# A change to a kernel

A Trainium2 kernel in raw Bass. Each change is traced through the code before it is run; then its result is given, and at the end why.

## The inputs

From the reference program:

~~~python
kernel_name = 'mk_prb_d1_jaxref_r4_09bffb'
_drawn_inputs = setup_inputs
def setup_inputs(seed: int=0):
    np.random.seed(seed)
    _w = jnp.asarray
    def _L0_attn_setup():
        import jax, jax.numpy as jnp
        import numpy as np
        import math
        N_EMBD = 512
        N_HEADS = 16
        HEAD_DIM = N_EMBD // N_HEADS
        CTX = 512
        def alibi_bias(seq_len: int, n_heads: int) -> jnp.ndarray:
            i = jnp.arange(seq_len)[:, None]
            j = jnp.arange(seq_len)[None, :]
            pos = jnp.where(j <= i, (j - i).astype(jnp.float32), 0.0)
            slopes = 2.0 ** (-8.0 / jnp.arange(1, n_heads + 1, dtype=jnp.float32))
            return slopes[:, None, None] * pos[None, :, :]
        def causal_mask(seq_len: int) -> jnp.ndarray:
            i = jnp.arange(seq_len)[:, None]
            j = jnp.arange(seq_len)[None, :]
            return jnp.where(j > i, -jnp.inf, 0.0).astype(jnp.float32)
        key = jax.random.key(seed)
        k_x, k_qkv, k_o = jax.random.split(key, 3)
        scale = 1.0 / math.sqrt(N_EMBD)
        x = jax.random.normal(k_x, (2, CTX, N_EMBD), dtype=jnp.float32)
        W_qkv = jax.random.normal(k_qkv, (N_EMBD, 3 * N_EMBD), dtype=jnp.float32) * scale
        W_o = jax.random.normal(k_o, (N_EMBD, N_EMBD), dtype=jnp.float32) * scale
        return {'x': x, 'W_qkv': W_qkv, 'W_o': W_o}
    _L0_attn_in = _L0_attn_setup()
    def _L0_ffn_setup():
        import jax, jax.numpy as jnp
        import numpy as np
        B, S, H, E = (4, 512, 512, 8)
        key = jax.random.key(seed)
        k_x, k_wg, k_w, k_b = jax.random.split(key, 4)
        x = jax.random.normal(k_x, (B, S, H), dtype=jnp.float32)
        wg = jax.random.normal(k_wg, (H, E), dtype=jnp.float32) * (1.0 / np.sqrt(H))
        W = jax.random.normal(k_w, (E, H, H), dtype=jnp.float32) * (1.0 / np.sqrt(H))
        b = jax.random.normal(k_b, (E, H), dtype=jnp.float32) * 0.01
        return {'x': x, 'wg': wg, 'W': W, 'b': b}
    _L0_ffn_in = _L0_ffn_setup()
    _d = {'L0_attn_x': _L0_attn_in['x'], 'L0_attn_W_qkv': _L0_attn_in['W_qkv'], 'L0_attn_W_o': _L0_attn_in['W_o'], 'L0_ffn_wg': _L0_ffn_in['wg'], 'L0_ffn_W': _L0_ffn_in['W'], 'L0_ffn_b': _L0_ffn_in['b']}
    _x0 = _d['L0_attn_x']
    _d['L0_attn_x'] = jax.random.normal(jax.random.fold_in(jax.random.key(seed), 1), (2, 2048, 512), dtype=_x0.dtype)
    del _x0
    return _d
def setup_inputs(seed=0):
    import zlib
    import numpy as np
    out = dict(_drawn_inputs(seed))
    spreads = {}
    factors = {'L0_ffn_b': 8.0}
    for name, (base, spread) in spreads.items():
        noise = np.random.default_rng([zlib.crc32(name.encode()), seed]).standard_normal(out[name].shape)
        drawn = base * np.exp(spread * noise) if base else spread * noise
        out[name] = jnp.asarray(drawn.astype(out[name].dtype))
    for name, factor in factors.items():
        out[name] = (out[name] * factor).astype(out[name].dtype)
    return out
~~~

## The kernel

This version passes the check below. Parts that the changes do not touch are left out, as marked.

~~~python
from contextlib import ExitStack
import numpy as np
import concourse.bass as bass
from concourse import mybir
from concourse.alu_op_type import AluOpType as ALU
F32 = mybir.dt.float32
F32R = mybir.dt.float32r
BF16 = mybir.dt.bfloat16
I32 = mybir.dt.int32
ACT = mybir.ActivationFunctionType
AX = mybir.AxisListType
P = 128
B, S, D = 2, 2048, 512
H, DH = 16, 32
E = 8
N = B * S
CH = 512
NCH = N // CH
TPC = CH // P
NT = N // P
KC = D // P
HG = P // DH
G = B * H // HG
GB = H // HG
QT = S // P
QC = S // CH
SLOT_TILES = NT + E - 1
SLOTS = (SLOT_TILES + 1) * P
Y_BUFS = 2
EPS = 1e-5
NEG = -1e30
SCALE = float(np.float32(1.0) / np.sqrt(np.float32(DH)))
SLOPES = [float(np.float32(2.0) ** (np.float32(-8.0) / np.float32(i))) for i in range(1, H + 1)]
ROW_ALIBI = 3 * DH
ROW_MAX = ROW_ALIBI + 2
ROWS = ROW_MAX + 2
ROUNDS = [(c, jb) for c in range(QC) for jb in range(TPC * (c + 1))]
NR = len(ROUNDS)
MAX_UNITS = [(i, kc, hh) for i in range(QT) for kc in range(i // TPC + 1) for hh in range(HG)]
NMU = len(MAX_UNITS)
NSU = NR * HG
S_BANKS, M_BANKS, P_SLOTS = 3, 3, 4
PAIR_OF = {}
# ... lines 44 to 46 left out
NPAIR = len(PAIR_OF) // 2
PAIR_LAST = {p: r for r, p in PAIR_OF.items()}
LAST_ROUND = [max(r for r, (cc, _) in enumerate(ROUNDS) if cc == c) for c in range(QC)]
UNIT, FOLD, TURN, SPLIT = "unit", "fold", "turn", "split"
OF_CHUNK = [[u for u, (i, _, _) in enumerate(MAX_UNITS) if i // TPC == c] for c in range(QC)]
def spread(events, rounds):
    n = len(rounds)
    return {r: events[len(events) * k // n:len(events) * (k + 1) // n] for k, r in enumerate(rounds)}
def units_of(dg, *chunks):
    return [(dg, UNIT, u) for c in chunks for u in OF_CHUNK[c]]
def plan(parts, chains):
    out = [[] for _ in range(NR)]
    for part in parts:
        for r, events in part.items():
            out[r] += events
    for dg, c, r in chains:
        out[r] = [(dg, FOLD, c), *out[r], (dg, TURN, c)]
        out[r + 1] = [(dg, SPLIT, c), *out[r + 1]]
    return out
AHEAD = 9
RATE = NMU // NR
STREAM = units_of(1, *range(QC))
EARLY = STREAM[:RATE * (NR - AHEAD)]
LATE = [(0, UNIT, u) for _, _, u in STREAM[RATE * (NR - AHEAD):]]
PLAN_MID = plan([spread(LATE, range(0, AHEAD)), spread(EARLY, range(AHEAD, NR))],
                [(0, 3, AHEAD), (1, 0, AHEAD + 4), (1, 1, AHEAD + 12), (1, 2, AHEAD + 24)])
PLAN_LAST = plan([spread(LATE, range(0, AHEAD))], [(0, 3, AHEAD)])
PLAN_BEFORE = [units_of(0, 0) + [(0, FOLD, 0)] + units_of(0, 1)[:8] + [(0, TURN, 0), (0, SPLIT, 0)] + units_of(0, 1)[8:]]
PLAN_FIRST = plan([spread(units_of(0, 2), range(0, 9)), spread(units_of(0, 3), range(9, 20)),
                   spread(EARLY, range(20, NR))],
                  [(0, 1, 0), (0, 2, 9), (0, 3, 20), (1, 0, 23), (1, 1, 28), (1, 2, 36)])
def max_banks(this, before, ahead):
    mine = [e for events in this for e in events if e[1] in (UNIT, TURN)]
    theirs = [e for events in before for e in events if e[1] in (UNIT, TURN)]
    out = {}
    for k, e in enumerate(mine):
        bank = (len(mine) - 1 - k) % M_BANKS
        last = None
        if k >= M_BANKS:
            last = mine[k - M_BANKS]
        elif theirs:
            dg, kind, n = theirs[len(theirs) - 1 - bank]
            last = (dg - ahead, kind, n)
        out[e] = bank, last
    return out
BANKS_BEFORE = max_banks(PLAN_BEFORE, [], 0)
BANKS_FIRST = max_banks(PLAN_FIRST, PLAN_BEFORE, 0)
BANKS_MID = max_banks(PLAN_MID, PLAN_MID, 1)
BANKS_LAST = max_banks(PLAN_LAST, PLAN_MID, 1)
def plan_of(g, last):
    if last:
        return PLAN_LAST, BANKS_LAST
    if isinstance(g, int) and g == 0:
        return PLAN_FIRST, BANKS_FIRST
    return PLAN_MID, BANKS_MID
LEAVE_AT = {(LAST_ROUND[c] + 1) % NR: ((LAST_ROUND[c] + 1) // NR, c) for c in range(QC)}
QUARTERS = 4
INVERT_AT = {(LAST_ROUND[c] + 2 + k) % NR: ((LAST_ROUND[c] + 2 + k) // NR, c, k)
             for c in range(QC) for k in range(QUARTERS)}
Y_BEFORE_PAIR = {min([p for p in range(NPAIR) if PAIR_LAST[p] > (LAST_ROUND[c] + 2 + QUARTERS) % NR] or [NPAIR]):
                 ((LAST_ROUND[c] + 2 + QUARTERS) // NR, c) for c in range(QC)}
class Memory:
    pass
def wait_past(eng, sem, count):
    if not isinstance(count, int) or count > 0:
        eng.wait_ge(sem, count)
def earlier_user(u, ring, per_group):
    if u >= ring:
        return 0, u - ring
    return 1, max(v for v in range(per_group) if v % ring == u % ring)
def prenorm_alibi_attention_plus_top1_experts(nc, x, w_qkv, w_o, w_g, w_e, b_e, out):
    m = Memory()
    m.x, m.out = x.rearrange("b s d -> (b s) d"), out.rearrange("b s d -> (b s) d")
    m.w_qkv, m.w_o, m.w_g, m.w_e, m.b_e = w_qkv, w_o, w_g, w_e, b_e
    m.q_hi_d = nc.dram_tensor("q_hi_d", [G, P, S], F32).ap()
    m.q_lo_d = nc.dram_tensor("q_lo_d", [G, P, S], F32).ap()
    m.k_hi_d = nc.dram_tensor("k_hi_d", [G, P, S], F32).ap()
    m.k_lo_d = nc.dram_tensor("k_lo_d", [G, P, S], F32).ap()
    m.v_d = nc.dram_tensor("v_d", [N, D], F32).ap()
    m.xn_d = nc.dram_tensor("xn_d", [N, D], F32).ap()
    m.y_d = nc.dram_tensor("y_d", [G, P, S], F32).ap()
    m.slot_x_d = nc.dram_tensor("slot_x_d", [SLOTS, D], F32).ap()
    m.slot_y_d = nc.dram_tensor("slot_y_d", [SLOT_TILES * P, D], F32).ap()
    m.k_rows_d = nc.dram_tensor("k_rows_d", [4, H, S], F32).ap()
    m.q_rows_d = nc.dram_tensor("q_rows_d", [6, HG, S], F32).ap()
    with ExitStack() as held:
        def sb(name, shape, dt):
            return held.enter_context(nc.sbuf_tensor(name, shape, dt))
        m.ident = sb("ident", [P, P], F32)
        m.ident_bf = sb("ident_bf", [P, P], BF16)
        m.mask_qk = sb("mask_qk", [P, P], BF16)
        m.mask_kq = sb("mask_kq", [P, P], BF16)
        m.ones = sb("ones", [P, DH], F32)
        m.slot = sb("slot", [P, NT], I32)
# ... lines 141 to 145 left out
        with ExitStack() as c:
            with nc.sbuf_tensor("w_nat", [P, 2, E, KC, D], F32) as m.w_nat:
                pass
            m.q_aug = c.enter_context(nc.sbuf_tensor("q_aug", [P, 2, HG, S], F32R))
            m.k_aug = c.enter_context(nc.sbuf_tensor("k_aug", [P, 2, HG, S], F32R))
            attend(nc, m)
            right = lambda n, s, d: held.enter_context(nc.sbuf_tensor(n, s, d, side="right"))
# ... lines 153 to 157 left out
def project_and_route(nc, m):
    NQK = 2 * D // P
    NG = NQK + TPC
    BANKS = 4
    AHEAD = 6
    NV = 12
    EIGHTS = P // H
    KEYS = S // EIGHTS
    ZEROED = 2
    with ExitStack() as c:
        sb = lambda n, s, d: c.enter_context(nc.sbuf_tensor(n, s, d))
        pb = lambda n, s, d: c.enter_context(nc.psum_tensor(n, s, d))
        sem = lambda n: c.enter_context(nc.semaphore(n))
# ... lines 171 to 260 left out
        def chunk_pairs(eng, body):
            body(0, 0, True)
            body(0, 1, True)
            with eng.Fori(1, NCH // 2 - 1) as i:
                body(i, 0, True)
                body(i, 1, True)
            body(NCH // 2 - 1, 0, True)
            body(NCH // 2 - 1, 1, False)
        with nc.Block() as block:
# ... lines 270 to 305 left out
            def _(pool):
# ... lines 307 to 350 left out
                pool.wait_ge(cols_loaded, 32)
                nc.gpsimd.tensor_scalar(key_f[:], key_all[:], passed_col[:, 0:1], None, ALU.subtract).then_inc(tables, 1)
                pool.wait_ge(tables, 7)
                nc.gpsimd.tensor_scalar(sk[:], key_f[:], slope_col[:, 0:1], None, ALU.mult).then_inc(tables, 1)
                pool.wait_ge(tables, 8)
                nc.gpsimd.tensor_copy(sk_hi[:], sk[:]).then_inc(tables, 1)
# ... lines 357 to 367 left out
                for n in range(0, SLOTS // P, ZEROED):
# ... lines 369 to 371 left out
                    pool.dma_start(slots[:, n:n + k, :], zero_f[:, 0:k * D].rearrange("p (n d) -> p n d", d=D)).then_inc(
                        zeros_stored, 16)
                pool.wait_ge(zeros_stored, 16 * len(range(0, SLOTS // P, ZEROED)))
                pool.wait_ge(rows_stored, 16 * 10)
            @block.vector
            def _(dve):
                def norm(ch, i, half):
# ... lines 379 to 386 left out
                    dve.wait_ge(var_done, v + 3)
                    nc.vector.tensor_scalar(mean[:], mean2[:], 0.5, None, ALU.mult).then_inc(var_done, 1)
                    nc.vector.tensor_tensor(diff_sq[:], diff[:], diff[:], ALU.mult).then_inc(var_done, 1)
                    dve.wait_ge(var_done, v + 5)
# ... lines 391 to 410 left out
                def low_parts(ch, half):
                    for k in range(KC):
                        dve.wait_ge(tr_hi_done, ch * KC + k + 1)
                        nc.vector.tensor_tensor(xT_lo[:, half, k], trans_ps[:, k % 2], xT_hi[:, half, k].bitcast(F32),
                                                ALU.subtract).then_inc(tr_lo_done, 1)
                steps = [0]
                def step(ins):
                    steps[0] += 1
                    ins.then_inc(step_done, 1)
                    dve.wait_ge(step_done, steps[0])
                def by_tile(a):
                    return a.unsqueeze(2).to_broadcast([P, NT, E])
                v = nc.vector
                def shift_logits():
                    dve.wait_ge(made, 6)
                    step(v.tensor_copy(rank_f[:], rank_i[:]))
                    step(v.tensor_copy(full_f[:], full_i[:]))
                    dve.wait_ge(logits_ready, 1)
                    step(v.tensor_copy(lg2[:], log_ps[:, :, E:2 * E]))
                    step(v.tensor_tensor(lg[:], log_ps[:, :, 0:E], lg2[:], ALU.add))
                    step(v.tensor_reduce(col[:], lg[:], AX.X, ALU.max))
                    v.tensor_tensor(lg[:], lg[:], by_tile(col[:]), ALU.subtract).then_inc(shifted, 1)
                def gates():
                    dve.wait_ge(exp_done, 1)
                    step(v.tensor_reduce(col[:], ex[:], AX.X, ALU.add))
                    step(v.reciprocal(rcp[:], col[:]))
                    step(v.tensor_tensor(probs[:], ex[:], by_tile(rcp[:]), ALU.mult))
                    step(v.tensor_reduce(m.gate[:], probs[:], AX.X, ALU.max))
                def first_of_largest():
                    step(v.tensor_tensor(cand[:], probs[:], by_tile(m.gate[:]), ALU.is_equal))
                    step(v.tensor_tensor(cand[:], cand[:], rank_f[:].unsqueeze(1).to_broadcast([P, NT, E]), ALU.mult))
                    step(v.tensor_reduce(col[:], cand[:], AX.X, ALU.max))
                    step(v.tensor_tensor(hot[:], cand[:], by_tile(col[:]), ALU.is_equal))
                    v.tensor_copy(hot_bf[:], hot[:]).then_inc(hot_ready, 1)
# ... lines 445 to 477 left out
                def route_before(e):
                    if e == 2:
                        shift_logits()
                    elif e == 4:
                        gates()
                    elif e == 5:
                        first_of_largest()
# ... lines 485 to 513 left out
            def _(act):
                def root_of(ch):
                    act.wait_ge(var_done, ch * NV + 7)
                    nc.scalar.activation(root[:], var_eps[:], ACT.Sqrt).then_inc(root_done, 1)
                def high_parts(ch, half):
                    for k in range(KC):
                        act.wait_ge(transposed, ch * KC + k + 1)
                        nc.scalar.activation(xT_hi[:, half, k], trans_ps[:, k % 2], ACT.Copy).then_inc(tr_hi_done, 1)
                def body(i, half, more):
# ... lines 523 to 528 left out
                    for e in range(NQK):
# ... lines 530 to 536 left out
                        nc.scalar.activation(st_hi[:, e % BANKS], group_ps[:, e % BANKS], ACT.Copy,
                                             scale=SCALE if e < NQK // 2 else 1.0).then_inc(copied, 1)
                    for a in range(TPC):
                        act.wait_ge(group_done, ch * NG + NQK + a + 1)
# ... lines 541 to 549 left out
            def _(pe):
                def transposes(ch, half):
                    pe.wait_ge(xn_done, (ch + 1) * TPC)
                    for k in range(KC):
                        wait_past(pe, tr_lo_done, ch * KC + k - 1)
                        for a in range(TPC):
                            last = nc.tensor.transpose(trans_ps[:, k % 2, a * P:(a + 1) * P],
                                                       xn[:, half, a, k * P:(k + 1) * P], m.ident[:])
                        last.then_inc(transposed, 1)
                def body(i, half, more):
# ... lines 560 to 567 left out
                    for n in range(NG):
# ... lines 569 to 575 left out
                        if n == NQK and not more:
                            pe.wait_ge(hot_ready, 1)
                            nc.tensor.matmul(rank_ps, tri[:], hot_bf[:], start=True, stop=True)
                            nc.tensor.matmul(total_ps, ones_bf[:], hot_bf[:], start=True, stop=True).then_inc(counted, 1)
                        if n == 0:
                            wait_past(pe, copied, ch * NG)
# ... lines 582 to 598 left out
def attend(nc, m):
    with ExitStack() as c:
        sb = lambda n, s, d: c.enter_context(nc.sbuf_tensor(n, s, d))
        pb = lambda n, s, d: c.enter_context(nc.psum_tensor(n, s, d))
        sem = lambda n: c.enter_context(nc.semaphore(n))
# ... lines 604 to 610 left out
        neg_max = sb("neg_max", [P, P], F32)
# ... lines 612 to 615 left out
        score_ps = pb("score_ps", [P, S_BANKS, CH], F32)
        max_ps = pb("max_ps", [P, M_BANKS, CH], F32)
        y_ps = pb("y_ps", [P, CH], F32)
        den_ps = pb("den_ps", [P, CH], F32)
        aug_loaded = [sem("aug_loaded0"), sem("aug_loaded1")]
# ... lines 621 to 624 left out
        max_scored, max_taken = sem("max_scored"), sem("max_taken")
        max_blank, folded, neg_done, max_turned, max_hi_done, max_lo_done = (
            sem("max_blank"), sem("folded"), sem("neg_done"), sem("max_turned"), sem("max_hi_done"), sem("max_lo_done"))
        bias_ready, scored, exp_done, pv_done, pair_added, pair_used = (
            sem("bias_ready"), sem("scored"), sem("probs_ready"), sem("pv_done"), sem("pair_added"), sem("pair_used"))
# ... lines 630 to 632 left out
        AUG = 16 * 8
        MAX_ROWS = 16 * (1 + 2 * HG)
        def groups(eng, step):
            step(0, 0, True, False)
            step(1, 1, False, False)
            with eng.Fori(1, G // 2 - 1) as i:
                step(2 * i, 0, False, False)
                step(2 * i + 1, 1, False, False)
            step(G - 2, 0, False, False)
            step(G - 1, 1, False, True)
        def base(eng, g, per_group):
            if isinstance(g, int):
                return g * per_group
            r = eng.alloc_register(f"base{nc.next_id()}")
            eng.reg_mov(r, g * per_group)
            return eng.snap(r, min_val=2 * per_group, max_val=G * per_group)
        with nc.Block() as block:
            @block.sync
            def _(sp):
                def load_qk(g, half, here, loaded):
                    gb = g % GB
                    for part, (kk, qq) in enumerate(((m.k_hi_d, m.q_hi_d), (m.k_lo_d, m.q_hi_d), (m.k_hi_d, m.q_lo_d))):
                        rows = slice(part * DH, (part + 1) * DH)
                        for aug, d in ((k_aug, kk), (q_aug, qq)):
                            sp.dma_start(aug[rows, half, :, here].bitcast(F32),
                                         d[g].rearrange("(h d) n -> d h n", d=DH)[:, :, here]).then_inc(loaded, 16)
                    sp.dma_start(k_aug[ROW_ALIBI:ROWS, half, :, here].bitcast(F32),
                                 m.k_rows_d.rearrange("r (g h) n -> g r h n", h=HG)[gb][:, :, here]).then_inc(loaded, 16)
                    sp.dma_start(q_aug[ROW_ALIBI:ROWS, half, :, here].bitcast(F32), m.q_rows_d[0:4, :, here]).then_inc(loaded, 16)
                def load(g, half):
                    wait_past(sp, pv_done, (g - 1) * NR)
                    if isinstance(g, int) and g == 1:
                        sp.wait_ge(slots_stored, 16 * NT)
                    if isinstance(g, int) and g == 0:
                        load_qk(g, half, slice(0, S // 2), first_loaded)
                        load_qk(g, half, slice(S // 2, S), aug_loaded[half])
                    else:
                        load_qk(g, half, slice(0, S), aug_loaded[half])
                    gb = g % GB
                    v_bg = m.v_d.rearrange("(b j p) (g e) -> b g p j e", b=B, p=P, e=P)
                    sp.dma_start(v_sb[:, half], v_bg[g // GB, gb]).then_inc(v_loaded[half], 16)
                def max_rows(g, cc, half):
                    n, here = g * QC + cc, slice(cc * CH, (cc + 1) * CH)
                    sp.wait_ge(max_lo_done, n + 1)
                    sp.dma_start(q_aug[ROW_ALIBI:ROW_MAX, half, :, here].bitcast(F32), m.q_rows_d[4:6, :, here]).then_inc(
                        max_rows_loaded[cc % 2], 16)
                    for row, part in ((ROW_MAX, max_hi), (ROW_MAX + 1, max_lo)):
                        for hh in range(HG):
                            sp.dma_start(q_aug[row:row + 1, half, hh, here].bitcast(F32),
                                         part[hh * TPC:(hh + 1) * TPC, cc % 2].bitcast(F32)).then_inc(max_rows_loaded[cc % 2], 16)
                def y_out(g, cc):
                    sp.wait_ge(y_done, g * QC + cc + 1)
                    sp.dma_start(m.y_d[g, :, cc * CH:(cc + 1) * CH], y_sb[:, cc % 2]).then_inc(y_stored[cc % 2], 16)
                def step(g, half, first, last):
                    if first:
                        max_rows(0, 1, 0)
# ... lines 689 to 691 left out
                    else:
                        sp.wait_ge(pv_done, g * NR)
                        for e in range(E):
                            sp.dma_start(m.w_nat[:, 1 - e // (E // 2), e % (E // 2)], m.w_e[e].rearrange("(k p) n -> p k n", p=P)).then_inc(
# ... lines 696 to 726 left out
            def _(pool):
                def bias_of(g, half):
                    wait_past(pool, exp_done, (g - 1) * NSU)
                    nc.gpsimd.tensor_copy(bias[:, half], m.alibi_bias[:, bass.ts(g % GB, HG * QT)]).then_inc(bias_ready, 1)
                bias_of(0, 0)
                xn_t = m.xn_d.rearrange("(n p) d -> p n d", p=P)
                pool.wait_ge(aug_loaded[0], AUG)
                for k, buffer in enumerate((q_aug, k_aug)):
                    rows_sb = buffer[:, 1].bitcast(F32).rearrange("p h (n d) -> p (h n) d", d=D)
                    pool.dma_start(rows_sb, xn_t[:, k * NT // 2:(k + 1) * NT // 2]).then_inc(xn_loaded[k], 16)
                for k, buffer in enumerate((q_aug, k_aug)):
                    rows_sb = buffer[:, 1].bitcast(F32).rearrange("p h (n d) -> p (h n) d", d=D)
                    pool.wait_ge(xn_loaded[k], 16)
                    for n in range(NT // 2):
                        t = k * NT // 2 + n
                        pool.indirect_dma_start(
                            m.slot_x_d, bass.IndirectOffsetOnAxis(ap=m.slot[:, t:t + 1], axis=0),
                            rows_sb[:, n], None).then_inc(slots_stored, 16)
                def normalise(g, cc):
                    n = g * QC + cc
                    pool.wait_ge(inverted, (n + 1) * QUARTERS)
                    nc.gpsimd.tensor_tensor(y_sb[:, cc % 2], y_sb[:, cc % 2], den_sb[:, cc % 2], ALU.mult).then_inc(y_done, 1)
                def step(g, half, first, last):
                    if not last:
                        bias_of(g + 1, 1 - half)
                    exps, used = base(pool, g, NSU), base(pool, g, NPAIR)
                    for p in range(NPAIR + 1):
# ... lines 754 to 763 left out
                        for hh in range(HG):
                            pool.wait_ge(exp_done, exps + (r1 * HG + hh + 1))
                            nc.gpsimd.tensor_tensor(pair_sum[:, p % 2, hh], probs[:, s0, hh], probs[:, s1, hh],
                                                    ALU.add).then_inc(pair_added, 1)
# ... lines 768 to 770 left out
            def _(dve):
                nc.vector.memset(neg_max[:], 0.0).then_inc(max_blank, 1)
                dve.wait_ge(max_blank, 1)
                part = part_max[:].rearrange("p (h i) k -> p h i k", h=HG)
                def take_max(u, bank, units):
                    i, kc, hh = MAX_UNITS[u]
                    w = min(CH, (i + 1) * P - kc * CH)
                    dve.wait_ge(max_scored, units + (u + 1))
                    nc.vector.tensor_reduce(part_max[:, hh * QT + i, kc:kc + 1], max_ps[:, bank, 0:w], AX.X,
                                            ALU.max).then_inc(max_taken, 1)
                def fold(g, cc, units):
                    n = g * QC + cc
                    dve.wait_ge(max_taken, units + (OF_CHUNK[cc][-1] + 1))
                    nc.vector.tensor_reduce(row_max[:].rearrange("p (h i) -> p h i", h=HG),
                                            part[:, :, cc * TPC:(cc + 1) * TPC, 0:cc + 1], AX.X, ALU.max).then_inc(folded, 1)
                    wait_past(dve, max_turned, n)
                    dve.wait_ge(folded, n + 1)
                    nc.vector.tensor_tensor(neg_max[:, 0:HG * TPC], m.max_shift[:, bass.ts(n % (GB * QC), HG * TPC)], row_max[:],
                                            ALU.subtract).then_inc(neg_done, 1)
                def low_rows(g, cc, bank):
                    dve.wait_ge(max_hi_done, g * QC + cc + 1)
                    nc.vector.tensor_tensor(max_lo[:, cc % 2], max_ps[0:HG * TPC, bank, 0:P], max_hi[:, cc % 2].bitcast(F32),
                                            ALU.subtract).then_inc(max_lo_done, 1)
                def maxima(events, banks, g, units):
                    for dg, kind, n in events:
                        if kind == UNIT:
                            take_max(n, banks[dg, kind, n][0], units[dg])
                        elif kind == FOLD:
                            fold(g + dg, n, units[dg])
                        elif kind == SPLIT:
                            low_rows(g + dg, n, banks[dg, TURN, n][0])
                def invert(g, cc, k):
                    dve.wait_ge(accs_left, 2 * (g * QC + cc + 1))
                    quarter = den_sb[:, cc % 2, bass.ts(k, CH // QUARTERS)]
                    nc.vector.reciprocal(quarter, quarter).then_inc(inverted, 1)
                def step(g, half, first, last):
                    events, banks = plan_of(g, last)
                    units = base(dve, g, NMU), None if last else base(dve, g + 1, NMU)
                    for r in range(NR):
                        maxima(events[r], banks, g, units)
                        if r in INVERT_AT:
                            back, cc, k = INVERT_AT[r]
                            if not (first and back):
                                invert(g - back, cc, k)
# ... lines 815 to 819 left out
            def _(act):
                def maxima(events, banks, g):
                    for dg, kind, n in events:
                        if kind == SPLIT:
                            act.wait_ge(max_turned, (g + dg) * QC + n + 1)
                            wait_past(act, max_rows_loaded[n % 2], MAX_ROWS * ((g + dg) * (QC // 2) + n // 2))
                            nc.scalar.activation(max_hi[:, n % 2], max_ps[0:HG * TPC, banks[dg, TURN, n][0], 0:P],
                                                 ACT.Copy).then_inc(max_hi_done, 1)
                def leave(g, cc):
                    act.wait_ge(pv_done, g * NR + LAST_ROUND[cc] + 1)
                    wait_past(act, y_stored[cc % 2], 16 * (g * (QC // 2) + cc // 2))
                    nc.scalar.activation(y_sb[:, cc % 2], y_ps[:], ACT.Copy).then_inc(accs_left, 1)
                    nc.scalar.activation(den_sb[:, cc % 2], den_ps[:], ACT.Copy).then_inc(accs_left, 1)
                def step(g, half, first, last):
                    events, banks = plan_of(g, last)
                    act.wait_ge(bias_ready, g + 1)
                    units, rounds, adds = base(act, g, NSU), base(act, g, NR), base(act, g, NPAIR * HG)
                    for r, (cc, jb) in enumerate(ROUNDS):
                        maxima(events[r], banks, g)
                        off = max(0, jb - TPC * cc) * P
                        back, e = earlier_user(r, P_SLOTS, NR)
                        if not (first and back):
                            act.wait_ge(pv_done, rounds + (e + 1 - back * NR))
                            if e in PAIR_OF:
                                act.wait_ge(pair_added, adds + ((PAIR_OF[e] + 1 - back * NPAIR) * HG))
                        dist = jb - TPC * cc + QT - TPC
                        for hh in range(HG):
                            act.wait_ge(scored, units + (r * HG + hh + 1))
                            nc.scalar.activation(probs[:, r % P_SLOTS, hh, off:CH],
                                                 score_ps[:, (r * HG + hh) % S_BANKS, off:CH], ACT.Exp,
                                                 bias=bias[:, half, hh * QT + dist:hh * QT + dist + 1]).then_inc(exp_done, 1)
                        if r in LEAVE_AT:
                            back, done = LEAVE_AT[r]
                            if not (first and back):
                                leave(g - back, done)
                maxima(PLAN_BEFORE[0], BANKS_BEFORE, 0)
                groups(act, step)
                leave(G - 1, QC - 1)
            @block.tensor
            def _(pe):
                def bank_free(event, g, taken):
                    if event:
                        dg, kind, n = event
                        if kind == UNIT:
                            pe.wait_ge(max_taken, taken[dg] + (n + 1))
                        else:
                            pe.wait_ge(max_lo_done, (g + dg) * QC + n + 1)
                def max_unit(half, u, bank):
                    i, kc, hh = MAX_UNITS[u]
                    w = min(CH, (i + 1) * P - kc * CH)
                    diag = kc == i // TPC
                    last = nc.tensor.matmul(max_ps[:, bank, 0:w], q_aug[0:ROW_MAX, half, hh, i * P:(i + 1) * P],
                                            k_aug[0:ROW_MAX, half, hh, kc * CH:kc * CH + w], start=True, stop=not diag)
                    if diag:
                        last = nc.tensor.matmul(max_ps[:, bank, w - P:w], m.ident_bf[:], m.mask_qk[:], start=False, stop=True)
                    last.then_inc(max_scored, 1)
                def maxima(events, banks, g, half, taken):
                    for dg, kind, n in events:
                        if (dg, kind, n) == (1, UNIT, 0):
                            pe.wait_ge(aug_loaded[1 - half], AUG * ((g + 1) // 2 + 1))
                        bank, earlier = banks[dg, kind, n]
                        bank_free(earlier, g, taken)
                        if kind == UNIT:
                            max_unit((half + dg) % 2, n, bank)
                        else:
                            pe.wait_ge(neg_done, (g + dg) * QC + n + 1)
                            nc.tensor.transpose(max_ps[:, bank, 0:P], neg_max[:], m.ident[:]).then_inc(max_turned, 1)
                def score_unit(half, r, hh, first, exps):
                    cc, jb = ROUNDS[r]
                    off = max(0, jb - TPC * cc) * P
                    diag = jb >= TPC * cc
                    u = r * HG + hh
                    back, e = earlier_user(u, S_BANKS, NSU)
                    if not (first and back):
                        pe.wait_ge(exp_done, exps + (e + 1 - back * NSU))
                    last = nc.tensor.matmul(score_ps[:, u % S_BANKS, off:CH], k_aug[0:ROWS, half, hh, jb * P:(jb + 1) * P],
                                            q_aug[0:ROWS, half, hh, cc * CH + off:(cc + 1) * CH], start=True, stop=not diag)
                    if diag:
                        last = nc.tensor.matmul(score_ps[:, u % S_BANKS, off:off + P], m.ident_bf[:], m.mask_kq[:],
                                                start=False, stop=True)
                    last.then_inc(scored, 1)
                def pair_product(p, start, adds):
                    for hh in range(HG):
                        pe.wait_ge(pair_added, adds + (p * HG + hh + 1))
                        last = nc.tensor.matmul(den_ps[hh * DH:(hh + 1) * DH, :], m.ones[:], pair_sum[:, p % 2, hh],
                                                start=start, stop=False)
                    last.then_inc(pair_used, 1)
                def value_products(g, half, r, exps, adds):
                    cc, jb = ROUNDS[r]
                    off = max(0, jb - TPC * cc) * P
                    final = r == LAST_ROUND[cc]
                    if jb == 0:
                        wait_past(pe, accs_left, 2 * (g * QC + cc))
                    pe.wait_ge(exp_done, exps + (r + 1) * HG)
                    if r - 2 in PAIR_LAST.values():
                        p = PAIR_OF[r - 2]
                        pair_product(p, ROUNDS[r - 2] == (cc, 1), adds)
                    if r not in PAIR_OF:
                        for hh in range(HG):
                            nc.tensor.matmul(den_ps[hh * DH:(hh + 1) * DH, off:CH], m.ones[:],
                                             probs[:, r % P_SLOTS, hh, off:CH], start=jb == 0, stop=final)
                    for hh in range(HG):
                        last = nc.tensor.matmul(y_ps[hh * DH:(hh + 1) * DH, off:CH],
                                                v_sb[:, half, jb, hh * DH:(hh + 1) * DH],
                                                probs[:, r % P_SLOTS, hh, off:CH], start=jb == 0, stop=final)
                    last.then_inc(pv_done, 1)
                def step(g, half, first, last):
                    if first:
                        pe.wait_ge(aug_loaded[0], AUG)
                    pe.wait_ge(v_loaded[half], 16 * (g // 2 + 1))
                    exps, adds = base(pe, g, NSU), base(pe, g, NPAIR * HG)
                    taken = base(pe, g, NMU), None if last else base(pe, g + 1, NMU)
                    plan, banks = plan_of(g, last)
                    for r in range(NR + 1):
                        events = [e for e in plan[r] if e[1] in (UNIT, TURN)] if r < NR else []
                        if r < NR and ROUNDS[r][1] == 0:
                            cc = ROUNDS[r][0]
                            pe.wait_ge(max_rows_loaded[cc % 2], MAX_ROWS * (g * (QC // 2) + cc // 2 + 1))
                        for hh in range(HG):
                            if r < NR:
                                score_unit(half, r, hh, first, exps)
                            maxima(events[len(events) * hh // HG:len(events) * (hh + 1) // HG], banks, g, half, taken)
                        if r:
                            value_products(g, half, r - 1, exps, adds)
                pe.wait_ge(first_loaded, AUG)
                maxima([e for e in PLAN_BEFORE[0] if e[1] in (UNIT, TURN)], BANKS_BEFORE, 0, 0, (0, None))
                groups(pe, step)
def run_experts(nc, m):
    with ExitStack() as c:
        sb = lambda n, s, d: c.enter_context(nc.sbuf_tensor(n, s, d))
        pb = lambda n, s, d: c.enter_context(nc.psum_tensor(n, s, d))
        sem = lambda n: c.enter_context(nc.semaphore(n))
        wT_hi, wT_lo = (t[:].rearrange("p a h n -> p (a h n)").rearrange("p (e k d) -> p e k d", e=E, k=KC)
                        for t in (m.q_aug, m.k_aug))
        w_nat = [m.w_nat[:, 1, e] for e in range(E // 2)] + [m.w_nat[:, 0, e] for e in range(E // 2)]
        w_order = [*range(E // 2, E), *range(E // 2)]
        bias_all = sb("bias_all", [P, E, D], F32)
        rows = sb("rows", [P, 2, D], F32)
        rT_hi = sb("rT_hi", [P, 2, KC, P], F32R)
        rT_lo = sb("rT_lo", [P, 2, KC, P], F32R)
        y_rows = sb("y_rows", [P, 2, D], F32)
        turn_ps = pb("turn_ps", [P, 8, D], F32)
        prod_ps = turn_ps[:, 2:4]
        b_loaded = sem("b_loaded")
        rows_loaded = [sem("rows_loaded0"), sem("rows_loaded1")]
        turned, hi_done, lo_done = sem("w_turned"), sem("w_hi_done2"), sem("w_lo_done2")
        r_turned, r_hi_done, r_lo_done = sem("r_turned"), sem("r_hi_done"), sem("r_lo_done")
# ... lines 967 to 970 left out
        NW = E * KC
        WO_AT = 1
        def is_tile(j, n):
            return isinstance(j, int) and j == n
        def tile_pairs(eng, body):
            body(0, 0, 0, True)
            body(1, 0, 1, True)
            with eng.Fori(1, SLOT_TILES // 2) as i:
                body(2 * i, i, 0, True)
                body(2 * i + 1, i, 1, True)
            body(SLOT_TILES - 1, SLOT_TILES // 2, 0, False)
        with nc.Block() as block:
            x_t = m.slot_x_d.rearrange("(n p) d -> n p d", p=P)
            y_t = m.slot_y_d.rearrange("(n p) d -> n p d", p=P)
            @block.sync
            def _(sp):
                sp.dma_start(bias_all[:], m.b_e.partition_broadcast(P)).then_inc(b_loaded, 16)
                sp.dma_start(rows[:, 0], x_t[0]).then_inc(rows_loaded[0], 16)
                sp.dma_start(rows[:, 1], x_t[1]).then_inc(rows_loaded[1], 16)
                def body(j, i, half, more):
                    if more:
                        sp.wait_ge(r_turned, j + 1)
                        sp.dma_start(rows[:, half], x_t[j + 2]).then_inc(rows_loaded[half], 16)
                tile_pairs(sp, body)
                sp.wait_ge(rows_loaded[1], 16 * (SLOT_TILES // 2 + 1))
# ... lines 996 to 999 left out
                def body(j, i, half, more):
                    pool.wait_ge(y_done, j + 1)
                    pool.dma_start(y_t[j], y_rows[:, half]).then_inc(y_stored[half], 16)
                    if is_tile(j, WO_AT):
                        pool.wait_ge(wo_lo_done, 1)
                        pool.dma_start(m.yT[:, 0], y_chunk(m, 0)).then_inc(y_loaded, 16)
# ... lines 1006 to 1014 left out
                def high_part(j, half):
                    act.wait_ge(r_turned, j + 1)
                    wait_past(act, prod_done, j - 1)
                    nc.scalar.activation(rT_hi[:, half], turn_ps[:, half].rearrange("p (k n) -> p k n", n=P),
                                         ACT.Copy).then_inc(r_hi_done, 1)
                def body(j, i, half, more):
                    if more:
                        high_part(j + 1, 1 - half)
                    if is_tile(j, WO_AT):
                        act.wait_ge(wo_loaded, 16)
                        nc.scalar.activation(m.wo_hi[:], m.yT[:, 0], ACT.Copy).then_inc(wo_hi_done, 1)
# ... lines 1026 to 1036 left out
                def low_part(j, half):
                    dve.wait_ge(r_hi_done, j + 1)
                    nc.vector.tensor_tensor(rT_lo[:, half], turn_ps[:, half].rearrange("p (k n) -> p k n", n=P),
                                            rT_hi[:, half].bitcast(F32), ALU.subtract).then_inc(r_lo_done, 1)
                def body(j, i, half, more):
                    if more:
                        low_part(j + 1, 1 - half)
                    e = dve.value_load(m.tile_expert[0:1, bass.ds(j, 1)], min_val=0, max_val=E - 1)
                    dve.wait_ge(prod_done, j + 1)
                    wait_past(dve, y_stored[half], 16 * i)
                    nc.vector.tensor_tensor(y_rows[:, half], prod_ps[:, half], bias_all[:, e], ALU.add).then_inc(y_done, 1)
                    if is_tile(j, WO_AT):
                        dve.wait_ge(wo_hi_done, 1)
                        nc.vector.tensor_tensor(m.wo_lo[:], m.yT[:, 0], m.wo_hi[:].bitcast(F32),
                                                ALU.subtract).then_inc(wo_lo_done, 1)
# ... lines 1052 to 1065 left out
                def turn_rows(j, i, half):
                    pe.wait_ge(rows_loaded[half], 16 * (i + 1))
                    wait_past(pe, r_lo_done, j - 1)
                    for k in range(KC):
                        last = nc.tensor.transpose(turn_ps[:, half, k * P:(k + 1) * P], rows[:, half, k * P:(k + 1) * P],
                                                   m.ident[:])
                    last.then_inc(r_turned, 1)
                def body(j, i, half, more):
                    if more:
                        turn_rows(j + 1, i + half, 1 - half)
                    e = pe.value_load(m.tile_expert[0:1, bass.ds(j, 1)], min_val=0, max_val=E - 1)
                    pe.wait_ge(r_lo_done, j + 1)
                    wait_past(pe, y_done, j - 1)
                    for k in range(KC):
                        for p, (r_part, w_part) in enumerate(((rT_hi, wT_hi), (rT_lo, wT_hi), (rT_hi, wT_lo))):
                            last = nc.tensor.matmul(prod_ps[:, half], r_part[:, half, k], w_part[:, e, k],
                                                    start=(k == 0 and p == 0), stop=(k == KC - 1 and p == 2))
                    last.then_inc(prod_done, 1)
                turn_rows(0, 0, 0)
                tile_pairs(pe, body)
def y_chunk(m, ch):
    return m.y_d.rearrange("(b g) p (c n) -> b c p g n", b=B, n=CH)[ch // QC, ch % QC]
def combine(nc, m):
    BUFS = 4
    with ExitStack() as c:
        sb = lambda n, s, d: c.enter_context(nc.sbuf_tensor(n, s, d))
        pb = lambda n, s, d: c.enter_context(nc.psum_tensor(n, s, d))
        sem = lambda n: c.enter_context(nc.semaphore(n))
# ... lines 1094 to 1111 left out
                def load_x(ch):
                    wait_past(sp, added, (ch - BUFS + 1) * TPC)
                    sp.dma_start(x_sb[:, ch % BUFS], x_c[ch]).then_inc(x_loaded[ch % BUFS], 16)
                def load_y(ch):
                    sp.wait_ge(yT_lo_done, ch - Y_BUFS + 1)
                    sp.dma_start(m.yT[:, ch % Y_BUFS], y_chunk(m, ch)).then_inc(yT_loaded[ch % Y_BUFS], 16)
# ... lines 1118 to 1130 left out
            def _(pool):
                for ch in range(NCH):
                    wait_past(pool, out_done, (ch - BUFS + 1) * TPC)
                    for a in range(TPC):
                        pool.indirect_dma_start(
                            e_sb[:, ch % BUFS, a], None, m.slot_y_d,
                            bass.IndirectOffsetOnAxis(ap=m.slot[:, bass.ds(ch * TPC + a, 1)], axis=0)).then_inc(
                                e_loaded[ch % BUFS], 16)
            @block.scalar
            def _(act):
                for ch in range(NCH):
                    if ch >= Y_BUFS:
                        act.wait_ge(yT_loaded[ch % Y_BUFS], 16 * (ch // Y_BUFS))
                    wait_past(act, attn_done, (ch - 1) * TPC)
                    nc.scalar.activation(yT_hi[:, ch % 2], m.yT[:, ch % Y_BUFS], ACT.Copy).then_inc(yT_hi_done, 1)
            @block.vector
            def _(dve):
                def low_part(ch):
                    dve.wait_ge(yT_hi_done, ch + 1)
                    nc.vector.tensor_tensor(yT_lo[:, ch % 2], m.yT[:, ch % Y_BUFS], yT_hi[:, ch % 2].bitcast(F32),
                                            ALU.subtract).then_inc(yT_lo_done, 1)
# ... lines 1152 to 1169 left out
            def _(pe):
                for ch in range(NCH):
                    pe.wait_ge(yT_lo_done, ch + 1)
                    for a in range(TPC):
                        n = ch * TPC + a
                        wait_past(pe, added, n + 1 - 2 * TPC)
                        for k in range(KC):
                            for p, (y_part, w_part) in enumerate(((yT_hi, m.wo_hi), (yT_lo, m.wo_hi), (yT_hi, m.wo_lo))):
                                last = nc.tensor.matmul(attn_ps[:, n % (2 * TPC)], y_part[:, ch % 2, k, a * P:(a + 1) * P],
                                                        w_part[:, k], start=(k == 0 and p == 0), stop=(k == KC - 1 and p == 2))
                        last.then_inc(attn_done, 1)
def kernel(**inputs):
# ... lines 1182 to 1186 left out
    for name in names:
        a = np.ascontiguousarray(inputs[name])
        arrays[f"in_{name}"] = a
        args.append(nc.dram_tensor(f"in_{name}", a.shape, mybir.dt.from_np(a.dtype), kind="ExternalInput").ap())
    args.append(nc.dram_tensor("out_rows", (B, S, D), F32, kind="ExternalOutput").ap())
# ... lines 1192 to 1195 left out
~~~

## The check

Each version is built for the chip and then run in the instruction-level simulator with its race detector on. The run must end, and the outputs must be finite and agree with the reference within bounds. A version can fail by a data race, a semaphore race, a deadlock, NaN or inf, wrong values, a read of memory that it has not written, or a refusal by the build. The simulator fills memory that was never written with NaN and refuses most reads of bytes that still belong to an earlier tile.

## Change 1, to the kernel above

~~~diff
--- before.py
+++ after.py
@@ -105,6 +105,19 @@
              for c in range(QC) for k in range(QUARTERS)}
 Y_BEFORE_PAIR = {min([p for p in range(NPAIR) if PAIR_LAST[p] > (LAST_ROUND[c] + 2 + QUARTERS) % NR] or [NPAIR]):
                  ((LAST_ROUND[c] + 2 + QUARTERS) // NR, c) for c in range(QC)}
+def is_diagonal(event):
+    if event[1] != UNIT:
+        return False
+    i, kc, _ = MAX_UNITS[event[2]]
+    return kc == i // TPC
+def blocks_of(events):
+    blocks = []
+    for e in events:
+        if blocks and len(blocks[-1]) < 2 and is_diagonal(blocks[-1][0]) == is_diagonal(e):
+            blocks[-1].append(e)
+        else:
+            blocks.append([e])
+    return blocks + [[]] * (2 - len(blocks))
 class Memory:
     pass
 def wait_past(eng, sem, count):
@@ -870,20 +883,29 @@
                     diag = kc == i // TPC
                     last = nc.tensor.matmul(max_ps[:, bank, 0:w], q_aug[0:ROW_MAX, half, hh, i * P:(i + 1) * P],
                                             k_aug[0:ROW_MAX, half, hh, kc * CH:kc * CH + w], start=True, stop=not diag)
-                    if diag:
-                        last = nc.tensor.matmul(max_ps[:, bank, w - P:w], m.ident_bf[:], m.mask_qk[:], start=False, stop=True)
-                    last.then_inc(max_scored, 1)
-                def maxima(events, banks, g, half, taken):
-                    for dg, kind, n in events:
-                        if (dg, kind, n) == (1, UNIT, 0):
-                            pe.wait_ge(aug_loaded[1 - half], AUG * ((g + 1) // 2 + 1))
-                        bank, earlier = banks[dg, kind, n]
-                        bank_free(earlier, g, taken)
-                        if kind == UNIT:
-                            max_unit((half + dg) % 2, n, bank)
-                        else:
-                            pe.wait_ge(neg_done, (g + dg) * QC + n + 1)
-                            nc.tensor.transpose(max_ps[:, bank, 0:P], neg_max[:], m.ident[:]).then_inc(max_turned, 1)
+                    if not diag:
+                        last.then_inc(max_scored, 1)
+                def mask_max_unit(u, bank):
+                    i, kc, hh = MAX_UNITS[u]
+                    w = min(CH, (i + 1) * P - kc * CH)
+                    if kc == i // TPC:
+                        nc.tensor.matmul(max_ps[:, bank, w - P:w], m.ident_bf[:], m.mask_qk[:], start=False,
+                                         stop=True).then_inc(max_scored, 1)
+                def mask_max_units(events, banks):
+                    for event in events:
+                        if event[1] == UNIT:
+                            mask_max_unit(event[2], banks[event][0])
+                def max_event(event, banks, g, half, taken):
+                    dg, kind, n = event
+                    if event == (1, UNIT, 0):
+                        pe.wait_ge(aug_loaded[1 - half], AUG * ((g + 1) // 2 + 1))
+                    bank, earlier = banks[event]
+                    bank_free(earlier, g, taken)
+                    if kind == UNIT:
+                        max_unit((half + dg) % 2, n, bank)
+                    else:
+                        pe.wait_ge(neg_done, (g + dg) * QC + n + 1)
+                        nc.tensor.transpose(max_ps[:, bank, 0:P], neg_max[:], m.ident[:]).then_inc(max_turned, 1)
                 def score_unit(half, r, hh, first, exps):
                     cc, jb = ROUNDS[r]
                     off = max(0, jb - TPC * cc) * P
@@ -894,10 +916,20 @@
                         pe.wait_ge(exp_done, exps + (e + 1 - back * NSU))
                     last = nc.tensor.matmul(score_ps[:, u % S_BANKS, off:CH], k_aug[0:ROWS, half, hh, jb * P:(jb + 1) * P],
                                             q_aug[0:ROWS, half, hh, cc * CH + off:(cc + 1) * CH], start=True, stop=not diag)
-                    if diag:
-                        last = nc.tensor.matmul(score_ps[:, u % S_BANKS, off:off + P], m.ident_bf[:], m.mask_kq[:],
-                                                start=False, stop=True)
-                    last.then_inc(scored, 1)
+                    if not diag:
+                        last.then_inc(scored, 1)
+                def mask_score_unit(r, hh):
+                    cc, jb = ROUNDS[r]
+                    off = (jb - TPC * cc) * P
+                    if off >= 0:
+                        nc.tensor.matmul(score_ps[:, (r * HG + hh) % S_BANKS, off:off + P], m.ident_bf[:], m.mask_kq[:],
+                                         start=False, stop=True).then_inc(scored, 1)
+                def mixed(heads, events, score, event_of):
+                    for k in range(max(len(heads), len(events))):
+                        for hh in heads[k:k + 1]:
+                            score(hh)
+                        for event in events[k:k + 1]:
+                            event_of(event)
                 def pair_product(p, start, adds):
                     for hh in range(HG):
                         pe.wait_ge(pair_added, adds + (p * HG + hh + 1))
@@ -935,14 +967,22 @@
                         if r < NR and ROUNDS[r][1] == 0:
                             cc = ROUNDS[r][0]
                             pe.wait_ge(max_rows_loaded[cc % 2], MAX_ROWS * (g * (QC // 2) + cc // 2 + 1))
-                        for hh in range(HG):
-                            if r < NR:
-                                score_unit(half, r, hh, first, exps)
-                            maxima(events[len(events) * hh // HG:len(events) * (hh + 1) // HG], banks, g, half, taken)
+                        blocks = blocks_of(events)
+                        for k, some in enumerate(blocks):
+                            heads = range(HG * k // len(blocks), HG * (k + 1) // len(blocks)) if r < NR else []
+                            mixed(heads, some, lambda hh: score_unit(half, r, hh, first, exps),
+                                  lambda event: max_event(event, banks, g, half, taken))
+                            for hh in heads:
+                                mask_score_unit(r, hh)
+                            mask_max_units(some, banks)
                         if r:
                             value_products(g, half, r - 1, exps, adds)
                 pe.wait_ge(first_loaded, AUG)
-                maxima([e for e in PLAN_BEFORE[0] if e[1] in (UNIT, TURN)], BANKS_BEFORE, 0, 0, (0, None))
+                events = [e for e in PLAN_BEFORE[0] if e[1] in (UNIT, TURN)]
+                for some in blocks_of(events):
+                    for event in some:
+                        max_event(event, BANKS_BEFORE, 0, 0, (0, None))
+                    mask_max_units(some, BANKS_BEFORE)
                 groups(pe, step)
 def run_experts(nc, m):
     with ExitStack() as c:
~~~

### Trace

1. Hunks in order.
 - Module level: new `is_diagonal` and `blocks_of`, pure Python over plan tuples.
 - `max_unit`: its mask matmul moves to `mask_max_unit`; `max_scored` is incremented in one or the other. Buffer: `max_ps` banks 0..2.
 - `maxima` on PE becomes `max_event`, one event per call, with the same waits (`aug_loaded`, `bank_free`, `neg_done`) and `max_turned`.
 - `score_unit`: its mask matmul moves to `mask_score_unit`; semaphore `scored`, buffer `score_ps` banks 0..2.
 - `mixed`: alternates heads and events.
 - `step` and the prologue on PE: loop over blocks, with masks last in each block.

2. Shape of the blocks. `blocks_of` appends only while `len(blocks[-1]) < 2` and the class matches, so a block is one or two events, all diagonal or all not. A TURN is non-diagonal. `[[]] * (2 - len(blocks))` pads to at least two blocks; a negative factor gives nothing. Indexing `blocks[-1][0]` is safe, since padding comes after the loop. Flattened, the order equals the plan's.

3. Head split `HG*k//len(blocks)`: 2 blocks give [0,1],[2,3]; 3 give [0],[1],[2,3]; 4 give one each; 5 give [],[0],[1],[2],[3]. All four heads appear once, and never more than two in a block. At r = NR, `events` is [] and `heads` is [], so nothing is issued before `value_products`.

4. Does a score unit wait on an exp whose mask is not yet issued? Unit u waits `exp_done` for u-3. Round r, h3 (u=4r+3) waits for 4r, which is h0. With 2 blocks h0 is masked at the end of block 0 and h3 is in block 1. With 3 blocks h0 is in block 0 and h3 in block 2. h0, h1 and h2 wait for units of round r-1, all masked. A block holding three heads would hang on S_BANKS = 3 only for units three apart, and none holds even three. No cycle here.

5. Do `scored` counts still name the right unit? All four heads of one round share `diag`. A diagonal round increments in `for hh in heads: mask_score_unit`, in head order; a plain round increments at the first matmul. `off >= 0` in the mask function is `jb >= TPC*cc`, and `max(0, ...)` gives the same offset there. Each unit increments exactly once. MATMULs complete in program order, as the Trainium skill's TensorE page states, so ACT's wait for `units + r*HG+hh+1` covers both matmuls.

6. Do `max_scored` counts still name the right unit? A plain unit incrementing ahead of an earlier diagonal one would release `take_max` too soon. Mixed classes never share a block, and the masks of a block precede the next block. Example, chunk 1: i=4 has kc=0 for four heads (plain), then kc=1 for four (diagonal): [N,N],[N,N],[D,D],[D,D]. Increments come in u order. A [TURN, N] block has only the plain increment on `max_scored`. The question closes on the equality test in `blocks_of`.

7. Accumulation bits. In a [D,D] block the first matmul of the second event has start=True while the first group is open. The PSUM page says the start matmul clears the whole 2 KiB bank in the written quadrants, so a shared bank would lose data. Banks are `(len(mine)-1-k) % 3`; consecutive k give different banks. Two scores use banks u%3 and (u+1)%3, also different. score_ps takes 3 banks, max_ps 3, y_ps and den_ps one each: 8 in all, each CH fp32 = 2048 B. A TURN in between goes to its own bank. Each start=False mask finds its bits set by its own first matmul, which covers `w-P:w` or `off:off+P`. Correct sums result.

8. `bank_free` inside a block. Event k waits for event k-3. For the pair (k-1,k) or (k,k+1), k-3 and k-2 lie in an earlier block, whose masks are already out. Across a round or group boundary the preceding blocks are complete as well. First group: PLAN_FIRST's k=0..2 refer to the last events of PLAN_BEFORE, all masked by the prologue loop.

9. Prologue by hand. k=0..15 are chunk 0, all diagonal, eight pairs. k=16..19 plain, two blocks; k=20..23 diagonal, two blocks. k=24 is TURN, paired with k=25 (i=5, kc=0, plain). TURN waits `neg_done` >= 1; DVE folds after `max_taken` 16, masks issued. k=25 waits for 22, masked. k=27 waits `max_lo_done` >= 1: DVE's SPLIT comes before its `take_max` of k=25, and needs ACT's `max_hi`, which needs only `max_turned`. It is reached.

10. TURN now may precede h3. A middle round, r=9, has NMU/NR = 4 units plus TURN. If these are [a,b],[c,d],[T], block 2 issues h2, T, h3. T waits `neg_done` for FOLD (0,3), which is first in DVE's round-9 list and needs the chunk's units from rounds 0..8. DVE before that has inverts of rounds up to 8, chunk 0's; they need `leave` in ACT round 4, long issued. Nothing asks for exps of round 9. Its `bank_free` is a unit in an earlier block. In no round does a TURN need the same round's heads.

11. Events before h0 (five or more blocks), and h0's increment withheld across event waits. Could DVE need ACT inside round r? SPLIT at r needs ACT's SPLIT at its start of round r, hence ACT's round r-1 exps and any `leave` there, which needs `pv_done` for LAST_ROUND = r-2, issued at PE iteration r-1. All are out already. After a TURN at the end of round r-1, the third event of round r waits `max_lo_done`, and is served by that SPLIT. DVE's round r+1 inverts come later.

12. `aug_loaded[1-half]` is awaited by event (1, UNIT, 0) in round 9 (20 in the first group). SP's `load` for g+1 waits `pv_done` g*NR, met at the end of the previous step. SP's step order is partly left out. A dependence on the round's complete exps would have held the earlier version too, because that event stood before h1; a dependence on h0 alone is not shown in any printed SP line.

13. Operand lifetime. The masks read only `ident_bf` with `mask_qk` or `mask_kq`, written earlier and not reused. q_aug/k_aug reads stay before the same round's `pv_done`. `max_rows_loaded` is still waited at the head of each chunk's first round, before `blocks_of`. The DMA over rows 96..97 waits `max_lo_done`, which follows `max_taken` of the chunk's units. WAR holds.

14. Names and binding. The lambdas use r and banks, and are called within the same iteration. `banks[event]` takes the same (dg, kind, n) tuples. The PE-side `maxima` has no remaining caller on the tensor queue; ACT and DVE own theirs. Operand shapes and dtypes are unchanged, so legality is unchanged.

15. Weighing. No fault found. The riskiest access is the deferred start=False mask after another group's start; it is closed by `bank = (len(mine) - 1 - k) % M_BANKS` with at most two per block, and by the class test in `blocks_of` for the counts. The forecast is that the version will pass, the small remainder being SP's unprinted order.

Verdict before the run: it passes the check (chance of passing: 94 in 100).

### Result

The version passed the check.

## Why change 1 passed

A near version failed with a data race:

~~~text
PsumBankConflict: PSUM bank conflict (core 0): DVE READ(max_ps) and the earlier PE WRITE(max_ps) both use PSUM bank 4, partitions 0-31, and nothing orders them: the earlier instruction is PE instruction #1436 and engine DVE is only synchronized with PE instructions through #1435.
Prior Instruction I-11203 :  PE Matmult out=[dt.float32@max_ps_set+640:[[1536, 128], [1, 128]]] in=[dt.bfloat16@mask_qk_set:[[128, 128], [1, 128]], dt.bfloat16@ident_bf_set:[[128, 128], [1, 128]]] start_tensor_calc=False stop_tensor_calc=True tile_size=(128, 128) tile_position=(0, 0)  update:S[max_scored]++1
[cut]
~~~

From that version to this one:

~~~diff
--- before.py
+++ after.py
@@ -106,4 +106,17 @@
 Y_BEFORE_PAIR = {min([p for p in range(NPAIR) if PAIR_LAST[p] > (LAST_ROUND[c] + 2 + QUARTERS) % NR] or [NPAIR]):
                  ((LAST_ROUND[c] + 2 + QUARTERS) // NR, c) for c in range(QC)}
+def is_diagonal(event):
+    if event[1] != UNIT:
+        return False
+    i, kc, _ = MAX_UNITS[event[2]]
+    return kc == i // TPC
+def blocks_of(events):
+    blocks = []
+    for e in events:
+        if blocks and len(blocks[-1]) < 2 and is_diagonal(blocks[-1][0]) == is_diagonal(e):
+            blocks[-1].append(e)
+        else:
+            blocks.append([e])
+    return blocks + [[]] * (2 - len(blocks))
 class Memory:
     pass
@@ -955,8 +968,7 @@
                             cc = ROUNDS[r][0]
                             pe.wait_ge(max_rows_loaded[cc % 2], MAX_ROWS * (g * (QC // 2) + cc // 2 + 1))
-                        blocks = max(2, -(-len(events) // 2))
-                        for k in range(blocks):
-                            heads = range(HG * k // blocks, HG * (k + 1) // blocks) if r < NR else []
-                            some = events[len(events) * k // blocks:len(events) * (k + 1) // blocks]
+                        blocks = blocks_of(events)
+                        for k, some in enumerate(blocks):
+                            heads = range(HG * k // len(blocks), HG * (k + 1) // len(blocks)) if r < NR else []
                             mixed(heads, some, lambda hh: score_unit(half, r, hh, first, exps),
                                   lambda event: max_event(event, banks, g, half, taken))
@@ -968,8 +980,8 @@
                 pe.wait_ge(first_loaded, AUG)
                 events = [e for e in PLAN_BEFORE[0] if e[1] in (UNIT, TURN)]
-                for k in range(0, len(events), 2):
-                    for event in events[k:k + 2]:
+                for some in blocks_of(events):
+                    for event in some:
                         max_event(event, BANKS_BEFORE, 0, 0, (0, None))
-                    mask_max_units(events[k:k + 2], BANKS_BEFORE)
+                    mask_max_units(some, BANKS_BEFORE)
                 groups(pe, step)
 def run_experts(nc, m):
~~~

The easiest thing to break was the count on `max_scored`. DVE's `take_max` waits `units + (u + 1)`, a count that names a unit only if increments come in unit order. A plain unit now increments at its first matmul, a diagonal one only in `mask_max_units`, after the block. A block holding a diagonal unit and then a plain one lets the plain unit's increment release DVE to read the diagonal unit's bank before its mask matmul. `is_diagonal(blocks[-1][0]) == is_diagonal(e)` in `blocks_of` forbids that pair.

The near version cut blocks by position. Its prologue pairs events 32 and 33: i=5, kc=1, head 3 (diagonal), then i=6, kc=0, head 0 (plain). Event 32 has bank (49-1-32) % 3 = 1, after three `score_ps` banks PSUM bank 4, and its mask starts at column w-P = 128, hence 512+128 = 640. The message shows `max_ps_set+640`, bank 4, a `mask_qk` matmul at #1436 and DVE synchronized only through #1435. That this prologue pair is the reported one is likely; the ids are not derivable from the page. The deciding rule comes from the code's counts; the message confirms it.

On a chip. No chip run of this version is shown, and a pass in the simulator leaves that open.

The trace in hindsight. The forecast was right. Step 6 decided it: a plain unit ahead of an earlier diagonal one "would release `take_max` too soon", closed by the class test. Step 10 is false in part. It says the inverts before round 9 are "chunk 0's"; rounds 5 to 8 are, but rounds 1 to 4 invert the previous group's chunk 3, which needs `leave` in ACT round 0. It also says FOLD needs units "from rounds 0..8"; chunk 3 has 64 units, 36 there and 28 in the previous group's rounds. Both are already issued, so the conclusion stands. Step 12 rested on SP's left-out step order; the pass settles that doubt for the simulator only.

When part of a unit's work, with its semaphore increment, is deferred to the end of a block while other units still increment the same semaphore at once, check that no block holds a deferred unit and then an immediate one, because a consumer waiting on a cumulative count takes the n-th increment for the n-th unit.
